# A change to a kernel

A Trainium2 kernel in raw Bass. Each change is traced through the code before it is run; then its result is given, and at the end why.

## The inputs

From the reference program:

~~~python
kernel_name = 'mk_recurrent_d2_jaxref_r8_3e0e69'
~~~

The reference program's inputs, by name, type and shape:

~~~text
L0_attn_x: float32 [8, 512, 128]
L0_attn_Wq: float32 [128, 128]
L0_attn_bq: float32 [128]
L0_attn_Wk: float32 [128, 128]
L0_attn_bk: float32 [128]
L0_attn_Wv: float32 [128, 128]
L0_attn_bv: float32 [128]
L0_attn_Wo: float32 [128, 128]
L0_attn_bo: float32 [128]
L0_ffn_ln_w: float32 [128]
L0_ffn_ln_b: float32 [128]
L0_ffn_router_w: float32 [128, 8]
L0_ffn_gate_w: float32 [8, 128, 256]
L0_ffn_up_w: float32 [8, 128, 256]
L0_ffn_down_w: float32 [8, 256, 128]
L0_ffn_sh_gate: float32 [128, 256]
L0_ffn_sh_up: float32 [128, 256]
L0_ffn_sh_down: float32 [256, 128]
L1_attn_W_in: float32 [128, 256]
L1_attn_conv_w: float32 [256, 1, 4]
L1_attn_conv_b: float32 [256]
L1_attn_W_x: float32 [256, 40]
L1_attn_W_dt: float32 [8, 256]
L1_attn_b_dt: float32 [256]
L1_attn_A_log: float32 [256, 16]
L1_attn_D: float32 [256]
L1_attn_W_out: float32 [256, 128]
L1_ffn_w_gate: int32 [384, 128]
L1_ffn_w_up: int32 [384, 128]
L1_ffn_w_down: int32 [128, 384]
~~~

## The kernel

This version passes the check below. Parts that the changes do not touch are left out, as marked.

~~~python
import concourse.bass as bass
from concourse import mybir
from contextlib import ExitStack
def attention_moe_mamba_ffn(nc, t, out):
    fp32 = mybir.dt.float32
    i32 = mybir.dt.int32
    u32 = mybir.dt.uint32
    ALU = mybir.AluOpType
    ACT = mybir.ActivationFunctionType
    X = mybir.AxisListType.X
    ds = bass.ds
    P = 128
    NB, L, D = t["x"].shape
    TPB = L // P
    NT = NB * TPB
    NE = t["router"].shape[1]
    I = t["gate"].shape[2]
    KI = I // P
    SLOT_TILES = NT + NE
    LN_EPS = 1e-5
    DI = t["W_in"].shape[1]
# ... lines 22 to 31 left out
    with ctx:
        def sb(name, shape, dt=fp32):
            return ctx.enter_context(nc.sbuf_tensor(name, shape, dt))
        def sem(name):
            return ctx.enter_context(nc.semaphore(name))
        xs_dram = nc.dram_tensor("xs_dram", [SLOT_TILES * P, D], fp32, kind="Internal").ap()
        ys_dram = nc.dram_tensor("ys_dram", [SLOT_TILES * P, D], fp32, kind="Internal").ap()
        bt_dram = nc.dram_tensor("bt_dram", [NB, NS, L], fp32, kind="Internal").ap()
        x_all = sb("x_all", [P, NT, D])
        res_all = sb("res_all", [P, NT, D])
        xnT_all = sb("xnT_all", [P, NB * L])
        nfT_all = sb("nfT_all", [P, NB * L])
        nf_all = sb("nf_all", [P, NT, D])
        vo_all = sb("vo_all", [P, NT, D])
        attn_all = sb("attn_all", [P, NT, D])
        const = sb("const", [P, t["const"].shape[1]])
        psum = ctx.enter_context(nc.psum_tensor("psum", [P, 8, 512], fp32))
        stats = sb("stats", [P, NT, 6])
# ... lines 50 to 54 left out
        W_dt = sb("W_dt", [P, DI])
        b_dt = sb("b_dt", [P, KH])
        A = sb("A", [P, KH, NS])
# ... lines 58 to 65 left out
        def sb(name, shape, dt=fp32):
            return layer0.enter_context(nc.sbuf_tensor(name, shape, dt))
# ... lines 68 to 73 left out
        Wv = sb("Wv", [P, D])
        WoT = sb("WoT", [P, D])
        Wvo = sb("Wvo", [P, D])
        vobias = sb("vobias", [P, D])
        cols = sb("cols", [P, 5])
        rows = sb("rows", [P, 3, D])
        router = sb("router", [P, NE])
        ident = const[:, 0:P]
        lower = const[:, P:2 * P]
        ones = const[:, 2 * P:3 * P]
        thr = const[:, 3 * P:3 * P + NT]
        slot_tile = const[:, 3 * P + NT:3 * P + NT + SLOT_TILES]
        eidx = const[:, 3 * P + NT + SLOT_TILES:3 * P + NT + SLOT_TILES + NE]
        bank = [psum[:, i, :] for i in range(8)]
        s_passed = sem("waits_passed")
        def alone(eng):
            eng.sem_inc(s_passed, 1)
        s_w = sem("weights_loaded")
        s_we = sem("attention_and_expert_weights_loaded")
        s_lw = sem("layer1_weights_loaded")
        s_x = [sem(f"x_loaded_{i}") for i in range(NB)]
        mean_r = sb("mean_r", [P, NT])
        rstd1 = sb("rstd1", [P, NT])
# ... lines 97 to 103 stand in the diff
            link(nc.vector.tensor_tensor(mean, me, mo, ALU.add))
            link(nc.vector.tensor_scalar(mean, mean, 0.5, None, ALU.mult))
            link(nc.vector.tensor_tensor(tmp, me, mo, ALU.subtract))
            link(nc.vector.tensor_tensor(tmp, tmp, tmp, ALU.mult))
            link(nc.vector.tensor_tensor(var, st[:, :, 2], st[:, :, 5], ALU.add))
            link(nc.vector.tensor_scalar(var, var, 1.0 / D, None, ALU.mult))
            link(nc.vector.scalar_tensor_tensor(var, tmp, 0.25, var, ALU.mult, ALU.add))
# ... lines 111 to 140 stand in the diff
                for b in range(NB):
                    sp.dma_start(x_all[:, b * TPB:(b + 1) * TPB, :],
                                 t["x"][b].rearrange("(j p) d -> p j d", p=P)).then_inc(s_x[b], 16)
                sp.wait_ge(s_w, 16 * 12)
                for dst, src in [(WqT[:, :], t["WqT"]), (WkT[:, :], t["WkT"]),
                                 (shgu[:, 0:I], t["sh_gate"]), (shgu[:, I:2 * I], t["sh_up"]),
                                 (shdown[:, :, :], t["sh_down"].rearrange("(k p) h -> p k h", p=P)),
                                 (gu[:, :, 0:I], t["gate"].rearrange("e h i -> h e i")),
                                 (gu[:, :, I:2 * I], t["up"].rearrange("e h i -> h e i")),
                                 (down[:, :, :, :], t["down"].rearrange("e (k p) h -> p e k h", p=P))]:
                    sp.dma_start(dst, src).then_inc(s_we, 16)
                sp.wait_ge(s_zero, 1)
                z4 = xs_dram.rearrange("(a p r) d -> a p (r d)", a=4, p=P)
# ... lines 154 to 159 stand in the diff
                         (router[:, :], t["router"])]
                loads += [(cols[:, i:i + 1], t[n].rearrange("(p a) -> p a", a=1))
                          for i, n in enumerate(("bq", "bk", "ln_w", "ln_b", "bv"))]
                loads += [(rows[:, i, :], t[n].rearrange("(a d) -> a d", a=1).to_broadcast([P, D]))
# ... lines 164 to 227 stand in the diff
                def link(ins):
# ... lines 229 to 348 stand in the diff
                link(nc.vector.tensor_tensor_scan(cum[:, :, :].rearrange("p e j -> p (e j)"),
                                                  cnt[:, :, :].rearrange("p e j -> p (e j)"),
                                                  cnt[:, :, :].rearrange("p e j -> p (e j)"),
                                                  0.0, ALU.add, ALU.bypass))
                link(nc.vector.tensor_tensor(slot[:, :, :], tot[:, :, None].to_broadcast([P, NE, NT]),
                                             thr[:, None, :].to_broadcast([P, NE, NT]), ALU.is_gt))
                link(nc.vector.tensor_reduce(ntile[:, :], slot[:, :, :], X, ALU.add))
                link(nc.vector.tensor_tensor_scan(tend[:, :], ntile[:, :], ntile[:, :], 0.0, ALU.add, ALU.bypass))
                link(nc.vector.tensor_tensor(base[:, :], tend[:, :], ntile[:, :], ALU.subtract))
                link(nc.vector.tensor_scalar(base[:, :], base[:, :], float(P), None, ALU.mult))
                link(nc.vector.tensor_tensor(base[:, :], base[:, :], cum[:, :, NT - 1], ALU.subtract))
# ... lines 360 to 373 left out
        with ExitStack() as ph:
            def sb3(name, shape, dt=fp32):
                return ph.enter_context(nc.sbuf_tensor(name, shape, dt))
            q_w = sb3("q_w", [P, L])
            k_w = sb3("k_w", [P, L])
            T2 = sb3("T2", [P, 2, L])
            T1 = sb3("T1", [P, 2, L])
            U = sb3("U", [P, L])
            W = sb3("W", [P, 2, L])
            PR = sb3("PR", [P, 2, L])
            PT = sb3("PT", [P, 2, TPB, P])
            wmax = sb3("wmax", [P, TPB])
            nbias = sb3("nbias", [P, TPB])
            rsum = sb3("rsum", [P, TPB])
            rinv = sb3("rinv", [P, TPB])
# ... lines 389 to 403 stand in the diff
            block = ph.enter_context(nc.Block())
            @block.gpsimd
# ... lines 406 to 426 stand in the diff
                    pe.wait_ge(S["shh"], at(b, "shh", 0))
                    nc.tensor.matmul(bank[5], WqT[:, :], xnT_all[:, ds(b * L, L)], start=True, stop=True)\
                        .then_inc(S["q_ps"], 1)
                    nc.tensor.matmul(bank[6], WkT[:, :], xnT_all[:, ds(b * L, L)], start=True, stop=True)\
                        .then_inc(S["k_ps"], 1)
                def scores(b, j):
                    if j == 0:
                        pe.wait_ge(S["q_sb"], at(b, "q_sb", 1))
                        pe.wait_ge(S["k_sb"], at(b, "k_sb", 1))
                    pe.wait_ge(S["u"], at(b, "u", j + 1 - 2))
                    nc.tensor.matmul(bank[j % 2], q_w[:, j * P:(j + 1) * P], k_w[:, :], start=True, stop=True)\
                        .then_inc(S["s_ps"], 1)
                def round_(b, more):
# ... lines 440 to 454 left out
                    def values(j):
                        w("pT_sb", j + 1)
                        if j == 0:
                            w("attn", 0)
                        for c in range(TPB):
                            ins = nc.tensor.matmul(bank[4][:, j * P:(j + 1) * P], PT[:, j % 2, c, :],
                                                   vo_all[:, ds(b * TPB + c, 1), :],
                                                   start=(c == 0), stop=(c == TPB - 1))
                        ins.then_inc(S["o_ps"], 1)
# ... lines 464 to 497 left out
            def _(act):
                def keys(b):
                    act.wait_ge(S["k_ps"], at(b, "k_ps", 1))
                    act.wait_ge(S["s_ps"], at(b, "s_ps", 0))
                    nc.scalar.activation(k_w[:, :], bank[6], ACT.Identity, bias=cols[:, 1:2]).then_inc(S["k_sb"], 1)
                def round_(b, more):
                    def w(n, c):
                        act.wait_ge(S[n], at(b, n, c))
                    def tanhs(j):
                        w("s_ps", j + 1)
                        w("u", j + 1 - 2)
                        nc.scalar.activation(T2[:, j % 2, :], bank[j % 2], ACT.Tanh, scale=0.5).then_inc(S["t2"], 1)
                        w("w", j + 1 - 2)
                        nc.scalar.activation(T1[:, j % 2, :], bank[j % 2], ACT.Tanh).then_inc(S["t1"], 1)
                    def probs(j):
# ... lines 513 to 516 left out
                        nc.scalar.activation(PR[:, j % 2, :], W[:, j % 2, :], ACT.Exp, bias=nbias[:, j:j + 1],
                                             scale=0.1, accum_out=rsum[:, j:j + 1]).then_inc(S["p"], 1)
                    def turned(j):
                        w("pT_ps", j + 1)
                        w("o_ps", j + 1 - 2)
                        nc.scalar.activation(PT[:, j % 2, :, :], bank[2 + j % 2].rearrange("p (c s) -> p c s", s=P),
                                             ACT.Copy).then_inc(S["pT_sb"], 1)
                    def shared(k):
                        w("shg_ps", k + 1)
                        w("sha", k)
                        nc.scalar.activation(sht[:, :], bank[5], ACT.Tanh, scale=0.5).then_inc(S["sht"], 1)
# ... lines 528 to 548 left out
            def _(dve):
                def attended(b):
                    dve.wait_ge(S["rinv"], at(b, "rinv", 1))
                    dve.wait_ge(S["o_ps"], at(b, "o_ps", TPB))
                    nc.vector.tensor_tensor(attn_all[:, ds(b * TPB, TPB), :],
                                            bank[4].rearrange("p (j d) -> p j d", d=D),
                                            rinv[:, :, None].to_broadcast([P, TPB, D]), ALU.mult).then_inc(S["attn"], 1)
                def queries(b):
                    dve.wait_ge(S["q_ps"], at(b, "q_ps", 1))
                    dve.wait_ge(S["s_ps"], at(b, "s_ps", 0))
                    nc.vector.tensor_scalar(q_w[:, :], bank[5], cols[:, 0:1], None, ALU.add).then_inc(S["q_sb"], 1)
                def round_(b, first, more):
                    def w(n, c):
                        dve.wait_ge(S[n], at(b, n, c))
                    def theta(j):
# ... lines 564 to 571 left out
                        nc.vector.scalar_tensor_tensor(W[:, j % 2, :], T1[:, j % 2, :], 1.5, U[:, :],
                                                       ALU.mult, ALU.add).then_inc(S["w"], 1)
                        w("w", j + 1)
                        w("nb", j + 1 - TPB)
                        nc.vector.tensor_reduce(wmax[:, j:j + 1], W[:, j % 2, :], X, ALU.max).then_inc(S["mx"], 1)
# ... lines 577 to 600 left out
                    nc.vector.tensor_tensor(res_all[:, ds(b * TPB, TPB), :], res_all[:, ds(b * TPB, TPB), :],
                                            bank[7].rearrange("p (j d) -> p j d", d=D), ALU.add).then_inc(S["res"], 1)
                    w("p", TPB)
                    w("attn", 0)
                    nc.vector.reciprocal(rinv[:, :], rsum[:, :]).then_inc(S["rinv"], 1)
# ... lines 606 to 611 left out
        with ExitStack() as ph:
            def sb4(name, shape, dt=fp32):
                return ph.enter_context(nc.sbuf_tensor(name, shape, dt))
# ... lines 615 to 624 left out
            S = {n: sem("p4_" + n) for n in names}
            s_in = [sem(f"p4_slots_loaded_{i}") for i in range(UN)]
            s_out = [sem(f"p4_slots_stored_{i}") for i in range(UN)]
            gu_flat = gu[:, :, :].rearrange("p e i -> p (e i)")
            down_flat = down[:, :, :, :].rearrange("p e k d -> p (e k d)")
            def at(r, n, c):
                return (r + 1) * names[n] + c
            def slots(dram, r, u):
                return dram[ds((r * UN + u) * P, P), :]
            block = ph.enter_context(nc.Block())
            @block.sync
            def _(sp):
                for u in range(UN):
                    sp.dma_start(xs_t[:, u, :], slots(xs_dram, 0, u)).then_inc(s_in[u], 16)
# ... lines 639 to 653 left out
                with sp.Fori(0, ROUNDS - 1) as r:
                    for u in range(UN):
                        sp.wait_ge(S["xT_ps"], at(r, "xT_ps", u + 1))
                        sp.dma_start(xs_t[:, u, :], slots(xs_dram, r + 1, u)).then_inc(s_in[u], 16)
# ... lines 658 to 665 left out
            def _(pool):
                for n, per in names.items():
                    pool.sem_inc(S[n], per)
                for u in range(UN):
                    pool.sem_inc(s_out[u], 16)
            @block.tensor
            def _(pe):
                def turn_x(r, u):
                    pe.wait_ge(s_in[u % UN], 16 * (r + u // UN + 1))
                    pe.wait_ge(S["xT"], at(r, "xT", u + 1 - 2))
                    nc.tensor.transpose(bank[u % 2][:, 0:P], xs_t[:, u % UN, :], ident).then_inc(S["xT_ps"], 1)
# ... lines 677 to 730 left out
            def _(act):
                def x_out(r, u):
                    act.wait_ge(S["xT_ps"], at(r, "xT_ps", u + 1))
                    act.wait_ge(S["gu_ps"], at(r, "gu_ps", u + 1 - 2))
                    nc.scalar.activation(xT[:, u % 2, :], bank[u % 2][:, 0:P], ACT.Copy).then_inc(S["xT"], 1)
                def tanh(r, u):
                    act.wait_ge(S["gu_ps"], at(r, "gu_ps", u + 1))
                    act.wait_ge(S["ha"], at(r, "ha", u + 1 - 2))
                    nc.scalar.activation(th[:, u % 2, :], bank[2 + u % 2][:, 0:I], ACT.Tanh, scale=0.5)\
                        .then_inc(S["th"], 1)
                x_out(0, 0)
                x_out(0, 1)
                with act.Fori(0, ROUNDS - 1) as r:
                    for u in range(UN):
                        tanh(r, u)
                        x_out(r, u + 2)
                for u in range(UN):
                    tanh(ROUNDS - 1, u)
                    if u + 2 < UN:
                        x_out(ROUNDS - 1, u + 2)
            @block.vector
            def _(dve):
                def hidden(r, u):
                    dve.wait_ge(S["th"], at(r, "th", u + 1))
                    dve.wait_ge(S["hm"], at(r, "hm", u))
                    nc.vector.scalar_tensor_tensor(ha[:, :], th[:, u % 2, :], 1.0, bank[2 + u % 2][:, 0:I],
                                                   ALU.add, ALU.mult).then_inc(S["ha"], 1)
# ... lines 758 to 781 left out
        with ExitStack() as ph:
            def sb5(name, shape, dt=fp32):
                return ph.enter_context(nc.sbuf_tensor(name, shape, dt))
            NQ = 2 * TPB
            moe_w = sb5("moe_w", [P, 2, TPB, D])
            pos_w = sb5("pos_w5", [P, 2, TPB], u32)
# ... lines 788 to 799 left out
            s_diag = sem("p5_tap_diagonals")
            s_taps = sem("p5_taps_ps")
            s_pw = [sem(f"p5_pos_ready_{i}") for i in range(2)]
            s_moe = [sem(f"p5_gathered_{i}") for i in range(2)]
            s_amin = sem("p5_A_bounded")
            s_aexp = sem("p5_A_exp")
            names = {n: 2 for n in ("gp", "gt", "gg", "sg", "x1", "xn", "xT_ps", "xT")}
            names |= {"bn": 1, "mv": 7, "var": 1, "std": 1, "rs": 1}
            S = {n: sem("p5_" + n) for n in names}
            def at(r, n, c):
                return (r + 1) * names[n] + c
            block = ph.enter_context(nc.Block())
            @block.gpsimd
            def _(pool):
                for n, per in names.items():
                    pool.sem_inc(S[n], per)
                with pool.Fori(0, NB // 2) as r:
                    for i in range(2):
                        pool.wait_ge(S["gp"], at(r, "gp", i + 1 - 2))
                        nc.gpsimd.tensor_copy(pos_w[:, i, :], pos[:, ds((r * 2 + i) * TPB, TPB)]).then_inc(s_pw[i], 1)
                        pool.wait_ge(s_pw[i], r + 1)
                        alone(pool)
                        for j in range(TPB):
                            pool.indirect_dma_start(
                                moe_w[:, i, j, :], None, ys_dram,
                                bass.IndirectOffsetOnAxis(ap=pos_w[:, i, j:j + 1], axis=0)).then_inc(s_moe[i], 16)
            @block.tensor
            def _(pe):
                pe.wait_ge(s_diag, 1)
                for h in range(KH):
                    for k in range(TAPS):
                        ins = nc.tensor.matmul(bank[2 + h][:, k * P:(k + 1) * P], ones, tapdiag[:, h, k, :],
                                               start=True, stop=True)
                ins.then_inc(s_taps, 1)
                with pe.Fori(0, NB // 2) as r:
                    for i in range(2):
                        pe.wait_ge(S["xn"], at(r, "xn", i + 1))
                        pe.wait_ge(S["xT"], at(r, "xT", i + 1 - 2))
                        for j in range(TPB):
                            ins = nc.tensor.transpose(bank[i][:, j * P:(j + 1) * P], xn1[:, i, j, :], ident)
                        ins.then_inc(S["xT_ps"], 1)
            @block.scalar
            def _(act):
                act.wait_ge(s_amin, 1)
                nc.scalar.activation(A[:, :, :], A[:, :, :], ACT.Exp).then_inc(s_aexp, 1)
                def turned(r, i):
                    act.wait_ge(S["xT_ps"], at(r, "xT_ps", i + 1))
                    nc.scalar.activation(xn1T_all[:, ds((r * 2 + i) * L, L)], bank[i], ACT.Copy).then_inc(S["xT"], 1)
                def round_(r, first):
                    for i in range(2):
                        act.wait_ge(S["gp"], at(r, "gp", i + 1))
                        act.wait_ge(S["gg"], at(r, "gg", i + 1 - 2))
                        nc.scalar.activation(gt[:, i, :], gp[:, i, :], ACT.Tanh, scale=0.5).then_inc(S["gt"], 1)
# ... lines 853 to 855 left out
                    act.wait_ge(S["var"], at(r, "var", 1))
                    act.wait_ge(S["rs"], at(r, "rs", 0))
                    nc.scalar.activation(std1[:, :], var1[:, :], ACT.Sqrt).then_inc(S["std"], 1)
# ... lines 859 to 864 left out
            def _(dve):
# ... lines 866 to 889 left out
                def norm(r):
                    dve.wait_ge(S["std"], at(r, "std", 1))
                    nc.vector.reciprocal(rs1[:, :], std1[:, :]).then_inc(S["rs"], 1)
                    dve.wait_ge(S["rs"], at(r, "rs", 1))
                    for i in range(2):
                        dve.wait_ge(S["xT_ps"], at(r, "xT_ps", i + 1 - 2))
# ... lines 896 to 899 left out
                        ins.then_inc(S["xn"], 1)
# ... lines 901 to 922 left out
                    def link(ins):
                        n[0] += 1
                        ins.then_inc(S["mv"], 1)
                        dve.wait_ge(S["mv"], at(r, "mv", n[0]))
                    mean_var(dve, link, mean1[:, :], var1[:, :], tmp1[:, :], st_w)
                    nc.vector.tensor_scalar(var1[:, :], var1[:, :], LN_EPS, None, ALU.add).then_inc(S["var"], 1)
# ... lines 929 to 946 left out
        with ExitStack() as ph:
            def sb6(name, shape, dt=fp32):
                return ph.enter_context(nc.sbuf_tensor(name, shape, dt))
            NP = NS // 2
# ... lines 951 to 955 left out
            def B_pair(q):
                half = Bbc if q < NP // 2 else Bbc2
# ... lines 958 to 989 left out
            def at(b, n, c):
                return (b + 2) * names[n] + c
# ... lines 992 to 1002 left out
            block = ph.enter_context(nc.Block())
            @block.sync
            def _(sp):
# ... lines 1006 to 1027 left out
            def _(pool):
# ... lines 1029 to 1093 left out
            def _(pe):
# ... lines 1095 to 1178 left out
            def _(act):
                act.wait_ge(s_set, 1)
                def decays(b, p, q):
                    if q == 0:
                        act.wait_ge(S["delta"], at(b, "delta", 1))
                    for h in range(KH):
                        i = 2 * q + h
                        act.wait_ge(S["scan"], at(b, "scan", i + 1 - RA))
                        for k in range(2):
                            ins = nc.scalar.activation(dA[:, i % RA, k, 1:L], delta[:, p, h, 1:L], ACT.Exp,
                                                       scale=A[:, h, 2 * q + k:2 * q + k + 1])
# ... lines 1190 to 1270 left out
            def _(dve):
# ... lines 1272 to 1372 left out
~~~

## The check

Each version is built for the chip and then run in the instruction-level simulator with its race detector on. The run must end, and the outputs must be finite and agree with the reference within bounds. A version can fail by a data race, a semaphore race, a deadlock, NaN or inf, wrong values, a read of memory that it has not written, or a refusal by the build. The simulator fills memory that was never written with NaN and refuses most reads of bytes that still belong to an earlier tile.

## Change 1, to the kernel above

~~~diff
--- before.py
+++ after.py
@@ -97,7 +97,6 @@
         rstd12 = sb("rstd12", [P, NT])
         score = sb("score", [P, NT])
         pos = sb("pos", [P, NT], u32)
-        logits = sb("logits", [P, NT, NE])
         guoff = sb("guoff", [P, SLOT_TILES], i32)
         def mean_var(dve, link, mean, var, tmp, st):
             me, mo = st[:, :, 1], st[:, :, 4]
@@ -111,30 +110,52 @@
         with ExitStack() as ph:
             def sb1(name, shape, dt=fp32):
                 return ph.enter_context(nc.sbuf_tensor(name, shape, dt))
-            var = sb1("var", [P, NT])
+            sumsq = sb1("sumsq", [P, NT])
             tmp = sb1("tmp", [P, NT])
-            std = sb1("std", [P, NT])
-            xn_w = sb1("xn_w", [P, TPB, D])
-            z_w = sb1("z_w", [P, TPB, D])
-            zw_w = sb1("zw_w", [P, TPB, D])
-            xnT_w = sb1("xnT_w", [P, L])
-            nfT_w = sb1("nfT_w", [P, L])
+            dif = sb1("dif", [P, NT])
+            std = sb1("std", [P, 2, NT])
+            eps = sb1("eps", [P, 1])
+            z_w = sb1("z_w", [P, 2, TPB, D])
             zeros = sb1("zeros", [P, SLOT_TILES * D // 4])
             bvb = sb1("bvb", [P, P])
-            names = {"xn_done": 1, "z_done": 1, "xT_ps": 1, "zT_ps": 1, "xnT_w_done": 1, "nfT_w_done": 1,
-                     "vo_ps": 1, "logit_ps": 1, "vo_done": 1, "logit_done": 1, "xnT_copied": 1,
-                     "xn_copied": 1, "nfT_copied": 1, "zw": 1, "nf": 1}
-            S = {n: sem("p1_" + n) for n in names}
+            top = sb1("top", [P, NT])
+            half = sb1("half", [P, NT])
+            eq = sb1("eq", [P, NT, NE])
+            first = sb1("first", [P, NT])
+            onehot = sb1("onehot", [P, NE, NT])
+            cnt = sb1("cnt", [P, NE, NT])
+            cum = sb1("cum", [P, NE, NT])
+            big = sb1("big", [P, SLOT_TILES, NE])
+            tot = sb1("tot", [P, NE])
+            ntile = sb1("ntile", [P, NE])
+            tend = sb1("tend", [P, NE])
+            base = sb1("base", [P, NE])
+            slot = sb1("slot", [P, NE, NT])
+            posf = sb1("posf", [P, NT])
+            exf = sb1("exf", [P, SLOT_TILES])
+            S = {n: sem("p1_" + n) for n in
+                 ("xn", "z", "xT_ps", "zT_ps", "xnT", "nfT", "vo_ps", "vo", "logit_ps", "top", "half", "score",
+                  "nf_ps", "xs")}
             s_dve = sem("p1_dve_step")
-            s_var = sem("p1_var_ready")
+            s_var = sem("p1_variance_ready")
             s_std = sem("p1_std_ready")
+            s_eps = sem("p1_eps_set")
+            s_rs = sem("p1_rstd_ready")
             s_zero = sem("p1_zeros_ready")
             s_zd = sem("p1_slots_zeroed")
+            s_ones = sem("p1_bv_ones")
             s_bvb = sem("p1_bv_broadcast")
             s_wvo = sem("p1_wvo_ps")
             s_wvo_sb = sem("p1_wvo_sb")
-            def at(b, n, c=1):
-                return (b + 1) * names[n] + c
+            s_vob = sem("p1_vo_bias_ready")
+            s_oh = sem("p2_onehot_ready")
+            s_cnt = sem("p2_counts_ps")
+            bX, bZ, bV, bN, bL = (0, 1), (2, 3), 4, (5, 7), 6
+            def tiles(b):
+                return range(b * TPB, (b + 1) * TPB)
+            def cols4(i):
+                return slice((i % TPB) * P, (i % TPB + 1) * P)
+            logit = bank[bL][:, 0:NT * NE].rearrange("p (j e) -> p j e", e=NE)
             block = ph.enter_context(nc.Block())
             @block.sync
             def _(sp):
@@ -154,6 +175,72 @@
                 for a in range(4):
                     sp.dma_start(z4[a], zeros[:, :]).then_inc(s_zd, 16)
                 sp.wait_ge(s_zd, 64)
+            @block.gpsimd
+            def _(pool):
+                nc.gpsimd.memset(eps[:, :], LN_EPS).then_inc(s_eps, 1)
+                nc.gpsimd.memset(bvb[:, :], 1.0).then_inc(s_ones, 1)
+                nc.gpsimd.memset(zeros[:, :], 0.0).then_inc(s_zero, 1)
+                nc.gpsimd.memset(W_dt[:, :], 0.0)
+                pool.wait_ge(s_ones, 1)
+                pool.wait_ge(s_w, 16 * 12)
+                nc.gpsimd.tensor_scalar(bvb[:, :], bvb[:, :], cols[:, 4:5], None, ALU.mult).then_inc(s_bvb, 1)
+            @block.tensor
+            def _(pe):
+                def turn_x(b):
+                    pe.wait_ge(S["xn"], b + 1)
+                    if b >= 2:
+                        pe.wait_ge(S["xnT"], b + 1 - 2)
+                    for i in tiles(b):
+                        ins = nc.tensor.transpose(bank[bX[b % 2]][:, cols4(i)], res_all[:, i, :], ident)
+                    ins.then_inc(S["xT_ps"], 1)
+                def turn_z(b):
+                    pe.wait_ge(S["z"], b + 1)
+                    if b >= 2:
+                        pe.wait_ge(S["nfT"], b + 1 - 2)
+                    for i in tiles(b):
+                        ins = nc.tensor.transpose(bank[bZ[b % 2]][:, cols4(i)], z_w[:, b % 2, i % TPB, :], ident)
+                    ins.then_inc(S["zT_ps"], 1)
+                def values(b):
+                    pe.wait_ge(S["xnT"], b + 1)
+                    if b:
+                        pe.wait_ge(S["vo"], b)
+                    for i in tiles(b):
+                        ins = nc.tensor.matmul(bank[bV][:, cols4(i)], xnT_all[:, i * P:(i + 1) * P], Wvo[:, :],
+                                               start=True, stop=True)
+                    ins.then_inc(S["vo_ps"], 1)
+                def route(b):
+                    pe.wait_ge(S["nfT"], b + 1)
+                    if b:
+                        pe.wait_ge(S["top"], b)
+                    for i in tiles(b):
+                        ins = nc.tensor.matmul(logit[:, i, :], nfT_all[:, i * P:(i + 1) * P], router[:, :],
+                                               start=True, stop=True)
+                    ins.then_inc(S["logit_ps"], 1)
+                def turn_back(b):
+                    if b >= 2:
+                        pe.wait_ge(S["xs"], b + 1 - 2)
+                    for i in tiles(b):
+                        ins = nc.tensor.transpose(bank[bN[b % 2]][:, cols4(i)], nfT_all[:, i * P:(i + 1) * P], ident)
+                    ins.then_inc(S["nf_ps"], 1)
+                pe.wait_ge(s_w, 16 * 12)
+                nc.tensor.matmul(bank[bN[1]][:, 0:D], Wv[:, :], WoT[:, :], start=True, stop=True)
+                pe.wait_ge(s_bvb, 1)
+                nc.tensor.matmul(bank[bV][:, 0:D], bvb[:, :], WoT[:, :], start=True, stop=True).then_inc(s_wvo, 1)
+                for b in range(NB + 1):
+                    if b < NB:
+                        turn_x(b)
+                        turn_z(b)
+                    if b == 0:
+                        pe.wait_ge(s_wvo_sb, 1)
+                        pe.wait_ge(s_vob, 1)
+                        continue
+                    values(b - 1)
+                    route(b - 1)
+                    turn_back(b - 1)
+                pe.wait_ge(s_oh, 1)
+                oh = onehot[:, :, :].rearrange("p e j -> p (e j)")
+                nc.tensor.matmul(bank[0][:, 0:NE * NT], ones, oh, start=True, stop=True)
+                nc.tensor.matmul(bank[1][:, 0:NE * NT], lower, oh, start=True, stop=True).then_inc(s_cnt, 1)
             @block.scalar
             def _(act):
                 loads = [(const[:, :], t["const"]), (Wv[:, :], t["Wv"]), (WoT[:, :], t["WoT"]),
@@ -164,64 +251,43 @@
                           for i, n in enumerate(("bo", "ln_w", "ln_b"))]
                 for dst, src in loads:
                     act.dma_start(dst, src).then_inc(s_w, 16)
+                def turned_x(b):
+                    act.wait_ge(S["xT_ps"], b + 1)
+                    nc.scalar.activation(xnT_all[:, b * L:(b + 1) * L], bank[bX[b % 2]], ACT.Copy).then_inc(S["xnT"], 1)
+                def turned_z(b):
+                    act.wait_ge(S["zT_ps"], b + 1)
+                    nc.scalar.activation(nfT_all[:, b * L:(b + 1) * L], bank[bZ[b % 2]], ACT.Identity,
+                                         bias=cols[:, 3:4], scale=cols[:, 2:3]).then_inc(S["nfT"], 1)
+                def half_scores(b):
+                    act.wait_ge(S["top"], b + 1)
+                    nc.scalar.activation(half[:, b * TPB:(b + 1) * TPB], top[:, b * TPB:(b + 1) * TPB], ACT.Tanh,
+                                         scale=0.5).then_inc(S["half"], 1)
+                def scaled(b):
+                    act.wait_ge(S["score"], b + 1)
+                    act.wait_ge(S["nf_ps"], b + 1)
+                    for i in tiles(b):
+                        ins = nc.scalar.activation(nf_all[:, i, :], bank[bN[b % 2]][:, cols4(i)], ACT.Copy,
+                                                   scale=score[:, i:i + 1])
+                    ins.then_inc(S["xs"], 1)
+                act.wait_ge(s_eps, 1)
                 act.wait_ge(s_var, 1)
-                nc.scalar.activation(std[:, :], var[:, :], ACT.Sqrt).then_inc(s_std, 1)
+                nc.scalar.activation(std[:, 0, :], sumsq[:, :], ACT.Sqrt, bias=eps[:, 0:1], scale=1.0 / D)\
+                    .then_inc(s_std, 1)
+                act.wait_ge(s_wvo, 1)
+                nc.scalar.activation(Wvo[:, :], bank[bN[1]][:, 0:D], ACT.Copy).then_inc(s_wvo_sb, 1)
                 act.wait_ge(s_var, 2)
-                nc.scalar.activation(tmp[:, :], var[:, :], ACT.Sqrt).then_inc(s_std, 1)
-                act.wait_ge(s_w, 16 * 12)
-                with act.Fori(0, NB) as b:
-                    act.wait_ge(S["xT_ps"], at(b, "xT_ps"))
-                    act.wait_ge(S["vo_ps"], at(b, "vo_ps", 0))
-                    act.wait_ge(S["xnT_copied"], at(b, "xnT_copied", 0))
-                    nc.scalar.activation(xnT_w[:, :], bank[0], ACT.Copy).then_inc(S["xnT_w_done"], 1)
-                    act.wait_ge(S["zT_ps"], at(b, "zT_ps"))
-                    act.wait_ge(S["logit_ps"], at(b, "logit_ps", 0))
-                    act.wait_ge(S["nfT_copied"], at(b, "nfT_copied", 0))
-                    nc.scalar.activation(nfT_w[:, :], bank[1], ACT.Identity, bias=cols[:, 3:4],
-                                         scale=cols[:, 2:3]).then_inc(S["nfT_w_done"], 1)
-                    act.wait_ge(S["nfT_w_done"], at(b, "nfT_w_done"))
-                    nc.scalar.activation(nfT_all[:, ds(b * L, L)], nfT_w[:, :], ACT.Copy).then_inc(S["nfT_copied"], 1)
-            @block.gpsimd
-            def _(pool):
-                nc.gpsimd.memset(zeros[:, :], 0.0).then_inc(s_zero, 1)
-                nc.gpsimd.memset(W_dt[:, :], 0.0)
-                for n, per in names.items():
-                    pool.sem_inc(S[n], per)
-                with pool.Fori(0, NB) as b:
-                    pool.wait_ge(S["xn_done"], at(b, "xn_done"))
-                    nc.gpsimd.tensor_copy(res_all[:, ds(b * TPB, TPB), :], xn_w[:, :, :]).then_inc(S["xn_copied"], 1)
-                    pool.wait_ge(S["xnT_w_done"], at(b, "xnT_w_done"))
-                    nc.gpsimd.tensor_copy(xnT_all[:, ds(b * L, L)], xnT_w[:, :]).then_inc(S["xnT_copied"], 1)
-            @block.tensor
-            def _(pe):
-                pe.wait_ge(s_w, 16 * 12)
-                nc.tensor.matmul(bank[4][:, 0:D], Wv[:, :], WoT[:, :], start=True, stop=True)
-                pe.wait_ge(s_bvb, 1)
-                nc.tensor.matmul(bank[4][:, D:2 * D], bvb[:, :], WoT[:, :], start=True, stop=True).then_inc(s_wvo, 1)
-                pe.wait_ge(s_wvo_sb, 1)
-                with pe.Fori(0, NB) as b:
-                    pe.wait_ge(S["xn_done"], at(b, "xn_done"))
-                    pe.wait_ge(S["xnT_w_done"], at(b, "xnT_w_done", 0))
-                    for j in range(TPB):
-                        ins = nc.tensor.transpose(bank[0][:, j * P:(j + 1) * P], xn_w[:, j, :], ident)
-                    ins.then_inc(S["xT_ps"], 1)
-                    pe.wait_ge(S["z_done"], at(b, "z_done"))
-                    pe.wait_ge(S["nfT_w_done"], at(b, "nfT_w_done", 0))
-                    for j in range(TPB):
-                        ins = nc.tensor.transpose(bank[1][:, j * P:(j + 1) * P], z_w[:, j, :], ident)
-                    ins.then_inc(S["zT_ps"], 1)
-                    pe.wait_ge(S["xnT_w_done"], at(b, "xnT_w_done"))
-                    pe.wait_ge(S["vo_done"], at(b, "vo_done", 0))
-                    for j in range(TPB):
-                        ins = nc.tensor.matmul(bank[2][:, j * P:(j + 1) * P], xnT_w[:, j * P:(j + 1) * P], Wvo[:, :],
-                                               start=True, stop=True)
-                    ins.then_inc(S["vo_ps"], 1)
-                    pe.wait_ge(S["nfT_w_done"], at(b, "nfT_w_done"))
-                    pe.wait_ge(S["logit_done"], at(b, "logit_done", 0))
-                    for j in range(TPB):
-                        ins = nc.tensor.matmul(bank[3][:, j * NE:(j + 1) * NE], nfT_w[:, j * P:(j + 1) * P],
-                                               router[:, :], start=True, stop=True)
-                    ins.then_inc(S["logit_ps"], 1)
+                nc.scalar.activation(std[:, 1, :], tmp[:, :], ACT.Sqrt, bias=eps[:, 0:1], scale=1.0 / D)\
+                    .then_inc(s_std, 1)
+                for b in range(NB):
+                    turned_x(b)
+                    turned_z(b)
+                    if b >= 1:
+                        half_scores(b - 1)
+                    if b >= 2:
+                        scaled(b - 2)
+                half_scores(NB - 1)
+                scaled(NB - 2)
+                scaled(NB - 1)
             @block.vector
             def _(dve):
                 n = [0]
@@ -229,120 +295,80 @@
                     n[0] += 1
                     ins.then_inc(s_dve, 1)
                     dve.wait_ge(s_dve, n[0])
+                def norms(b):
+                    dve.wait_ge(s_rs, 1)
+                    for i in tiles(b):
+                        ins = nc.vector.tensor_scalar(res_all[:, i, :], x_all[:, i, :], mean_r[:, i:i + 1],
+                                                      rstd1[:, i:i + 1], ALU.subtract, ALU.mult)
+                    ins.then_inc(S["xn"], 1)
+                def norms2(b):
+                    dve.wait_ge(s_rs, 2)
+                    if b >= 2:
+                        dve.wait_ge(S["zT_ps"], b + 1 - 2)
+                    for i in tiles(b):
+                        ins = nc.vector.tensor_scalar(z_w[:, b % 2, i % TPB, :], x_all[:, i, :], mean_r[:, i:i + 1],
+                                                      rstd12[:, i:i + 1], ALU.subtract, ALU.mult)
+                    ins.then_inc(S["z"], 1)
+                def values(b):
+                    dve.wait_ge(S["vo_ps"], b + 1)
+                    nc.vector.tensor_tensor(vo_all[:, b * TPB:(b + 1) * TPB, :],
+                                            bank[bV].rearrange("p (j d) -> p j d", d=D),
+                                            vobias[:, None, :].to_broadcast([P, TPB, D]), ALU.add).then_inc(S["vo"], 1)
+                def tops(b):
+                    dve.wait_ge(S["logit_ps"], b + 1)
+                    nc.vector.tensor_reduce(top[:, b * TPB:(b + 1) * TPB], logit[:, b * TPB:(b + 1) * TPB, :], X, ALU.max)\
+                        .then_inc(S["top"], 1)
+                def scores(b):
+                    dve.wait_ge(S["half"], b + 1)
+                    nc.vector.tensor_scalar(score[:, b * TPB:(b + 1) * TPB], half[:, b * TPB:(b + 1) * TPB], 0.5, 0.5,
+                                            ALU.mult, ALU.add).then_inc(S["score"], 1)
                 for b in range(NB):
                     dve.wait_ge(s_x[b], 16)
-                    for j in range(TPB):
-                        ins = nc.vector.bn_stats(stats[:, b * TPB + j, :], x_all[:, b * TPB + j, :])
+                    for i in tiles(b):
+                        ins = nc.vector.bn_stats(stats[:, i, :], x_all[:, i, :])
                 link(ins)
-                mean_var(dve, link, mean_r[:, :], var[:, :], tmp[:, :], stats)
-                nc.vector.tensor_copy(rstd12[:, :], var[:, :])
-                link(nc.vector.tensor_scalar(std[:, :], var[:, :], 1.0, None, ALU.mult))
-                link(nc.vector.tensor_scalar(var[:, :], var[:, :], LN_EPS, None, ALU.add))
-                nc.vector.tensor_copy(rstd1[:, :], var[:, :]).then_inc(s_var, 1)
+                me, mo = stats[:, :, 1], stats[:, :, 4]
+                nc.vector.tensor_tensor(dif[:, :], me, mo, ALU.subtract)
+                nc.vector.tensor_tensor(mean_r[:, :], me, mo, ALU.add)
+                link(nc.vector.tensor_tensor(sumsq[:, :], stats[:, :, 2], stats[:, :, 5], ALU.add))
+                nc.vector.tensor_scalar(mean_r[:, :], mean_r[:, :], 0.5, None, ALU.mult)
+                link(nc.vector.tensor_tensor(dif[:, :], dif[:, :], dif[:, :], ALU.mult))
+                nc.vector.scalar_tensor_tensor(sumsq[:, :], dif[:, :], 0.25 * D, sumsq[:, :], ALU.mult, ALU.add)\
+                    .then_inc(s_var, 1)
                 dve.wait_ge(s_std, 1)
-                link(nc.vector.reciprocal(rstd1[:, :], std[:, :]))
-                link(nc.vector.tensor_tensor(var[:, :], rstd1[:, :], rstd1[:, :], ALU.mult))
-                link(nc.vector.tensor_tensor(var[:, :], var[:, :], rstd12[:, :], ALU.mult))
-                nc.vector.tensor_scalar(var[:, :], var[:, :], LN_EPS, None, ALU.add).then_inc(s_var, 1)
+                nc.vector.reciprocal(rstd1[:, :], std[:, 0, :]).then_inc(s_rs, 1)
+                norms(0)
+                link(nc.vector.tensor_tensor(tmp[:, :], rstd1[:, :], rstd1[:, :], ALU.mult))
+                dve.wait_ge(s_var, 1)
+                nc.vector.tensor_tensor(tmp[:, :], tmp[:, :], sumsq[:, :], ALU.mult).then_inc(s_var, 1)
+                dve.wait_ge(s_wvo, 1)
+                nc.vector.tensor_tensor(vobias[:, :], bank[bV][:, 0:D], rows[:, 0, :], ALU.add).then_inc(s_vob, 1)
                 dve.wait_ge(s_std, 2)
-                link(nc.vector.reciprocal(tmp[:, :], tmp[:, :]))
-                link(nc.vector.tensor_tensor(rstd12[:, :], tmp[:, :], rstd1[:, :], ALU.mult))
-                dve.wait_ge(s_w, 16 * 12)
-                link(nc.vector.memset(bvb[:, :], 1.0))
-                nc.vector.tensor_scalar(bvb[:, :], bvb[:, :], cols[:, 4:5], None, ALU.mult).then_inc(s_bvb, 1)
-                dve.wait_ge(s_wvo, 1)
-                nc.vector.tensor_copy(Wvo[:, :], bank[4][:, 0:D])
-                link(nc.vector.tensor_tensor(vobias[:, :], bank[4][:, D:2 * D], rows[:, 0, :], ALU.add))
-                dve.sem_inc(s_wvo_sb, 1)
-                def norms(b):
-                    dve.wait_ge(S["xT_ps"], at(b, "xT_ps", 0))
-                    dve.wait_ge(S["xn_copied"], at(b, "xn_copied", 0))
-                    for j in range(TPB):
-                        ins = nc.vector.tensor_scalar(xn_w[:, j, :], x_all[:, ds(b * TPB + j, 1), :],
-                                                      mean_r[:, ds(b * TPB + j, 1)], rstd1[:, ds(b * TPB + j, 1)],
-                                                      ALU.subtract, ALU.mult)
-                    ins.then_inc(S["xn_done"], 1)
-                    dve.wait_ge(S["zT_ps"], at(b, "zT_ps", 0))
-                    dve.wait_ge(S["zw"], at(b, "zw", 0))
-                    for j in range(TPB):
-                        ins = nc.vector.tensor_scalar(z_w[:, j, :], x_all[:, ds(b * TPB + j, 1), :],
-                                                      mean_r[:, ds(b * TPB + j, 1)], rstd12[:, ds(b * TPB + j, 1)],
-                                                      ALU.subtract, ALU.mult)
-                    ins.then_inc(S["z_done"], 1)
-                    dve.wait_ge(S["z_done"], at(b, "z_done"))
-                    dve.wait_ge(S["nf"], at(b, "nf", 0))
-                    nc.vector.tensor_tensor(zw_w[:, :, :], z_w[:, :, :], rows[:, 1:2, :].to_broadcast([P, TPB, D]),
-                                            ALU.mult).then_inc(S["zw"], 1)
-                    dve.wait_ge(S["zw"], at(b, "zw"))
-                    nc.vector.tensor_tensor(nf_all[:, ds(b * TPB, TPB), :], zw_w[:, :, :],
-                                            rows[:, 2:3, :].to_broadcast([P, TPB, D]), ALU.add).then_inc(S["nf"], 1)
-                def values_logits(b):
-                    dve.wait_ge(S["vo_ps"], at(b, "vo_ps"))
-                    nc.vector.tensor_tensor(vo_all[:, ds(b * TPB, TPB), :],
-                                            bank[2].rearrange("p (j d) -> p j d", d=D),
-                                            vobias[:, None, :].to_broadcast([P, TPB, D]), ALU.add)\
-                        .then_inc(S["vo_done"], 1)
-                    dve.wait_ge(S["logit_ps"], at(b, "logit_ps"))
-                    nc.vector.tensor_copy(logits[:, ds(b * TPB, TPB), :],
-                                          bank[3][:, 0:TPB * NE].rearrange("p (j e) -> p j e", e=NE))\
-                        .then_inc(S["logit_done"], 1)
-                norms(0)
-                with dve.Fori(1, NB) as b:
+                link(nc.vector.reciprocal(rstd12[:, :], std[:, 1, :]))
+                nc.vector.tensor_tensor(rstd12[:, :], rstd12[:, :], rstd1[:, :], ALU.mult).then_inc(s_rs, 1)
+                norms2(0)
+                dve.wait_ge(s_vob, 1)
+                for b in range(1, NB):
                     norms(b)
-                    values_logits(b - 1)
-                values_logits(NB - 1)
-        with ExitStack() as ph:
-            def sb2(name, shape, dt=fp32):
-                return ph.enter_context(nc.sbuf_tensor(name, shape, dt))
-            top = sb2("top", [P, NT])
-            eq = sb2("eq", [P, NT, NE])
-            first = sb2("first", [P, NT])
-            onehot = sb2("onehot", [P, NE, NT])
-            cnt = sb2("cnt", [P, NE, NT])
-            cum = sb2("cum", [P, NE, NT])
-            big = sb2("big", [P, SLOT_TILES, NE])
-            tot = sb2("tot", [P, NE])
-            ntile = sb2("ntile", [P, NE])
-            tend = sb2("tend", [P, NE])
-            base = sb2("base", [P, NE])
-            slot = sb2("slot", [P, NE, NT])
-            posf = sb2("posf", [P, NT])
-            exf = sb2("exf", [P, SLOT_TILES])
-            s_oh = sem("p2_onehot_ready")
-            s_cnt = sem("p2_counts_ps")
-            s_top = sem("p2_top_ready")
-            s_tanh = sem("p2_tanh_ready")
-            s_dve2 = sem("p2_dve_step")
-            block = ph.enter_context(nc.Block())
-            @block.tensor
-            def _(pe):
-                pe.wait_ge(s_oh, 1)
-                oh = onehot[:, :, :].rearrange("p e j -> p (e j)")
-                nc.tensor.matmul(bank[0][:, 0:NE * NT], ones, oh, start=True, stop=True)
-                nc.tensor.matmul(bank[1][:, 0:NE * NT], lower, oh, start=True, stop=True).then_inc(s_cnt, 1)
-            @block.scalar
-            def _(act):
-                act.wait_ge(s_top, 1)
-                nc.scalar.activation(score[:, :], top[:, :], ACT.Tanh, scale=0.5).then_inc(s_tanh, 1)
-            @block.vector
-            def _(dve):
-                n = [0]
-                def link(ins):
-                    n[0] += 1
-                    ins.then_inc(s_dve2, 1)
-                    dve.wait_ge(s_dve2, n[0])
-                link(nc.vector.tensor_reduce(top[:, :], logits[:, :, :], X, ALU.max))
-                link(nc.vector.tensor_tensor(eq[:, :, :], logits[:, :, :],
-                                             top[:, :, None].to_broadcast([P, NT, NE]), ALU.is_equal))
-                dve.sem_inc(s_top, 1)
+                    norms2(b)
+                    if b >= 2:
+                        values(b - 2)
+                        tops(b - 2)
+                    if b >= 3:
+                        scores(b - 3)
+                for b in (NB - 2, NB - 1):
+                    values(b)
+                    tops(b)
+                    scores(b - 1)
+                dve.wait_ge(S["top"], NB)
+                link(nc.vector.tensor_tensor(eq[:, :, :], logit, top[:, :, None].to_broadcast([P, NT, NE]), ALU.is_equal))
+                scores(NB - 1)
                 link(nc.vector.tensor_tensor(eq[:, :, :], eq[:, :, :],
                                              eidx[:, None, :].to_broadcast([P, NT, NE]), ALU.mult))
                 link(nc.vector.tensor_reduce(first[:, :], eq[:, :, :], X, ALU.min))
                 link(nc.vector.tensor_tensor(onehot[:, :, :], first[:, None, :].to_broadcast([P, NE, NT]),
                                              eidx[:, :, None].to_broadcast([P, NE, NT]), ALU.is_equal))
                 dve.sem_inc(s_oh, 1)
-                dve.wait_ge(s_tanh, 1)
-                nc.vector.tensor_scalar(score[:, :], score[:, :], 0.5, 0.5, ALU.mult, ALU.add)
                 dve.wait_ge(s_cnt, 1)
                 link(nc.vector.tensor_copy(cnt[:, :, :], bank[0][:, 0:NE * NT].rearrange("p (e j) -> p e j", e=NE)))
                 link(nc.vector.tensor_reduce(tot[:, :], cnt[:, :, :], X, ALU.add))
@@ -389,15 +415,11 @@
             sht = sb3("sht", [P, L])
             sha = sb3("sha", [P, L])
             shh = sb3("shh", [P, KI, L])
-            xs_w = sb3("xs_w", [P, 2, TPB, D])
-            pos_w = sb3("pos_w", [P, 2, TPB], u32)
             names = {"q_ps": 1, "k_ps": 1, "q_sb": 1, "k_sb": 1, "s_ps": TPB, "t2": TPB, "t1": TPB, "u": TPB,
                      "w": TPB, "mx": TPB, "nb": TPB, "p": TPB, "pT_ps": TPB, "pT_sb": TPB, "o_ps": TPB,
                      "rinv": 1, "attn": 1, "shg_ps": KI, "sht": KI, "sha": KI, "shh": KI, "shd_ps": 1, "res": 1}
             S = {n: sem("p3_" + n) for n in names}
-            s_xs = [sem(f"p3_xs_ready_{i}") for i in range(2)]
-            s_pw = [sem(f"p3_pos_ready_{i}") for i in range(2)]
-            s_sc = [sem(f"p3_scattered_{i}") for i in range(2)]
+            s_sc = sem("p3_scattered")
             s_cr = sem("p3_credits_given")
             def at(b, n, c):
                 return (b + 1) * names[n] + c
@@ -406,21 +428,10 @@
             def _(pool):
                 for n, per in names.items():
                     pool.sem_inc(S[n], per)
-                with pool.Fori(0, NB // 2) as b2:
-                    for i in range(2):
-                        nc.gpsimd.tensor_copy(pos_w[:, i, :], pos[:, ds((b2 * 2 + i) * TPB, TPB)]).then_inc(s_pw[i], 1)
-                        nc.gpsimd.tensor_tensor(xs_w[:, i, :, :], nf_all[:, ds((b2 * 2 + i) * TPB, TPB), :],
-                                                score[:, ds((b2 * 2 + i) * TPB, TPB), None]
-                                                .to_broadcast([P, TPB, D]), ALU.mult).then_inc(s_xs[i], 1)
-                        pool.wait_ge(s_pw[i], b2 + 1)
-                        pool.wait_ge(s_xs[i], b2 + 1)
-                        alone(pool)
-                        for j in range(TPB):
-                            pool.indirect_dma_start(
-                                xs_dram, bass.IndirectOffsetOnAxis(ap=pos_w[:, i, j:j + 1], axis=0),
-                                xs_w[:, i, j, :], None).then_inc(s_sc[i], 16)
-                    for i in range(2):
-                        pool.wait_ge(s_sc[i], (b2 + 1) * 16 * TPB)
+                for i in range(NT):
+                    pool.indirect_dma_start(xs_dram, bass.IndirectOffsetOnAxis(ap=pos[:, i:i + 1], axis=0),
+                                            nf_all[:, i, :], None).then_inc(s_sc, 16)
+                pool.wait_ge(s_sc, NT * 16)
             @block.tensor
             def _(pe):
                 def queries_keys(b):
~~~

### Trace

1. Hunks in order.
 - `logits` is removed.
 - Phase 1 buffers change: `sumsq`, `dif`, a two-slot `std` and `z_w`, and `eps` arrive. The phase 2 buffers move in, and banks are renamed: X 0/1, Z 2/3, V 4, N 5/7, L 6.
 - A new Pool block sets `eps`, `bvb`, `zeros` and `W_dt`.
 - A new PE block unrolls over batches and adds `turn_back`.
 - ACT writes `xnT_all`, `nfT_all`, `half` and the scaled `nf_all`.
 - DVE gets new statistics, norms, tops and scores, and reads logits straight from PSUM.
 - The separate phase 2 block goes.
 - Phase 3 loses `xs_w`, `pos_w` and their semaphores. Pool scatters `nf_all` by `pos`, counted on `s_sc`.

2. Startup: can it close a cycle? The `loads` list has const, Wv, WoT and router (4), then 5 cols and 3 rows, so 12 and `16 * 12` agree. Pool waits `s_ones` 1 and `s_w` 192, scales `bvb` and raises `s_bvb`. PE waits `s_w`, writes bank 7, waits `s_bvb`, writes bank 4 and raises `s_wvo`. ACT does its first Sqrt after `s_eps` and `s_var` 1, then waits `s_wvo`. DVE reaches `s_var` 2 after `norms(0)`, needing only `s_std` 1. ACT then gives `s_std` 2, and DVE gives `s_rs` 2 and `norms2(0)`. PE passes `turn_x(0)`, `turn_z(0)` and the two setup waits. No cycle.

3. Statistics. `dif` and the `mean_r` sum precede a linked `sumsq`. The Trainium skill says VectorE's queue is strict FIFO but that the drain does not make a same-engine read-after-write safe, so the waits matter. `link` waits on the last of the three instructions, leaving no unwaited neighbour. `dif*dif` is linked too before the read into `sumsq`. The halved `mean_r` is issued before that link. The value is (M2a + M2b + 0.25·D·dif²), divided by D through `scale=1.0 / D`, plus `eps`: the old variance plus epsilon. The second one is var·rstd1² + eps, as before. `rstd1` is waited by `s_rs` 1 in `norms(0)` before it is squared. `tmp` is linked, `sumsq` is covered by `dve.wait_ge(s_var, 1)`, and the reciprocal of `std[:, 1, :]` is linked. No stale read remains.

4. Constants read without a direct `s_w` wait: DVE reads `rows` after `s_wvo`, and ACT reads `cols` after `s_wvo`. PE raised `s_wvo` only after its own `s_w` wait, so the order holds through PE. DVE's `eidx` and `thr` reads come later still. Closed.

5. First trips. PE b=0 does turn_x(0), turn_z(0). PE b=1 waits `xn` 2 and `z` 2, given by DVE b=1. DVE `norms2(1)` has no ring wait. Then PE runs `values(0)` on `xnT` 1, `route(0)` on `nfT` 1, and `turn_back(0)`. DVE b=2 does `norms(2)`, `norms2(2)` on `zT_ps` 1, `values(0)` and `tops(0)`. ACT b=1 does `turned_x(1)`, `turned_z(1)`, then `half_scores(0)` on `top` 1, which DVE b=2 supplies without needing ACT b=2.

6. Middle trip k. ACT k's `half_scores(k-1)` needs DVE trip k+1's `tops(k-1)`. That needs PE trip k's `route(k-1)`, which needs `nfT` k (ACT trip k-1) and `top` k-1 (DVE trip k). ACT k's `scaled(k-2)` needs `scores(k-2)` in DVE trip k+1, which needs `half` k-1 from ACT k-1, and `nf_ps` k-1 from PE trip k-1. PE trip k-1's `turn_back(k-2)` waits `xs` k-3, from `scaled(k-4)` in ACT trip k-2. Every edge points backward. No deadlock here.

7. Last trips. The DVE loop ends with `values(NB-3)` and `scores(NB-4)`; the tail gives values and tops for NB-2 and NB-1 with scores NB-3 and NB-2, then `scores(NB-1)`. ACT's loop ends at `half_scores(NB-2)` and `scaled(NB-3)`; the tail finishes the rest. PE's trip NB does `values(NB-1)`, `route(NB-1)`, and `turn_back(NB-1)` on `xs` NB-2. ACT's `scaled(NB-3)` gives that once DVE's tail has run `scores(NB-3)`. Each index is covered once, and the waits can be met.

8. PSUM banks: does any bank have two engines at once?
 - Bank 0/1: `turn_x(b)` waits `xnT` b-1, so `turned_x(b-2)` has finished.
 - Bank 2/3: the same through `nfT`.
 - Bank 4: `values(b)` waits `vo` b, and the first waits `s_vob`.
 - Bank 5/7: `turn_back(b)` waits `xs` b-1; bank 7's Wvo read is finished by `s_wvo_sb`.
 - Bank 6: `route(b)` waits `top` b, and `tops(b)` waits `logit_ps` b+1.
 - The counts into banks 0 and 1 follow PE's wait on `xnT` NB in `values(NB-1)`.
 
 All closed.

9. Do later `start=True` matmuls in bank 6 destroy earlier logits, now that `eq` reads all NT·NE columns at the end? The Trainium skill's PSUM page says the flag clears bits over the bank, not data, and unwritten bytes keep their values. No group accumulates across instructions, so the logits survive. Width: `bank[0][:, 0:NE * NT]` already fits one bank, so bank 6 does too.

10. SBUF hazards. `z_w[:, b % 2]` is rewritten after `zT_ps` b-1, so `turn_z(b-2)` has read it. `turn_back` reads `nfT_all` after `route`'s wait on `nfT` b+1. `top`, `half` and `score` use disjoint slices, each under its own semaphore. The final `eq` waits `top` NB. Its in-place multiply follows a link. `res_all` replaces the copy of `xn_w` and holds the same numbers.

11. Values and operands. `nfT_all` is w·z + b, transposed back through PE in fp32, then multiplied by `score[:, i:i + 1]`. The old Pool product was nf·score, so the scattered rows agree. A per-partition scale on ACTIVATE is legal by the ScalarE page, and `scaled` writes SBUF. Pool touches only SBUF; `cols[:, 4:5]` is a [P,1] scalar. `eq` has one PSUM input, within VectorE's limit of one.

12. Phase 3 scatter. `pos` and `nf_all` are completed in the earlier block. Dropping `alone(pool)` goes with dropping the waits before the DMA; Pool's neighbours there are only `sem_inc`s. `s_sc` totals NT·16 and is waited only at that total, so no partial count can satisfy it. The scatters are mutually unordered, but the old loop also had up to 2·TPB in flight to distinct rows. Descriptor volume grows to NT·128 rows. Seven resident arrays of NT·D·4 bytes bound NT well below 60 for D=128, so the rows stay under 8000, against rings of 16 partitions × 16 KiB at 16 bytes each, 16384 entries. Not a hang on these figures. The lines that form `pos` are left out and unchanged.

13. Space and semaphores. About 10 KiB of phase 1 windows go, against 4 KiB for `z_w` and a few KiB of routing buffers; phase 3 shrinks. Phase 1 to 3 semaphores apart from p3's names and `s_cr` fall from 34 to 29. No remaining printed use of a removed name appears.

14. Weighing: no fault was found. The riskiest new access is the whole-bank read of `logit` at `eq`; `dve.wait_ge(S["top"], NB)` and the earlier `logit_ps` waits close it. Next is the unpaced scatter, bounded above. The forecast is a pass, with residual doubt in the omitted position lines and builder rules for ACT Copy with a tensor scale.

Verdict before the run: it passes the check (chance of passing: 85 in 100).

### Result

The version passed the check. It also gave the right result on a Trainium2 chip.

## Why change 1 passed

A near version failed with a data race:

~~~text
PsumBankConflict: PSUM bank conflict (core 0): PE WRITE(psum) and the earlier DVE READ(psum) both use PSUM bank 6, partitions 0-31, and nothing orders them: the earlier instruction is DVE instruction #70 and engine PE is only synchronized with DVE instructions through #69.
Prior Instruction I-527 : DVE TensorReduce wait:S[p1_logit_ps]>=1 out=[dt.float32@top_set:[[32, 128], [1, 4]]] in=[dt.float32@psum_set+3072:[[4096, 128], [8, 4], [1, 8]]] op=AluOpType.max axis=AxisListType.X  update:S[p1_top]++1
[cut]
~~~

From that version to this one (the hunks that bear on the fault; 5 others are left out):

~~~diff
--- before.py
+++ after.py
@@ -208,4 +211,6 @@
                 def route(b):
                     pe.wait_ge(S["nfT"], b + 1)
+                    if b:
+                        pe.wait_ge(S["top"], b)
                     for i in tiles(b):
                         ins = nc.tensor.matmul(logit[:, i, :], nfT_all[:, i * P:(i + 1) * P], router[:, :],
~~~

The easiest place to break is PSUM bank 6. `route(b)` writes `logit[:, i, :]` from PE while `tops(b-1)` may still be reading its own columns of that bank on DVE. The columns differ, yet the PSUM page says two engines on one bank and quadrant collide even at disjoint columns.

In this version `if b: pe.wait_ge(S["top"], b)` in `route` keeps them apart. `tops(b-1)` raises `S["top"]` to b when its reduce completes, so `route(b)` starts only after that read. The other direction is held by `dve.wait_ge(S["logit_ps"], b + 1)`.

The near version lacks that wait. Its message names bank 6 and a DVE TensorReduce with `wait:S[p1_logit_ps]>=1` and `update:S[p1_top]++1`, which is `tops(0)`. The PE instruction is not printed; it is likely a matmul of `route(1)`. PE is synchronized with DVE only through #69, likely the add in `values(0)`, which PE meets through `S["vo"]`; the reduce is #70, one past it. The five other hunks that differ are not printed here; the added wait on `S["top"]` is enough to order the reduce that the message names before the later PE write to bank 6. The deciding rule stands in the PSUM page and the message; the passing version also ran correctly on the chip.

The trace in hindsight. The forecast was right. Step 8 decided it: "`route(b)` waits `top` b" is exactly the line whose absence gave the near version its conflict.

Step 6 is false in "Every edge points backward": ACT trip k waits on `tops(k-1)` in DVE trip k+1. No cycle follows, since that DVE trip needs ACT only through trip k-1.

Step 14 is false in "whole-bank read of `logit`": the message's stride 32 for `top` gives NT 32 and its inner count 8 gives NE, so `eq` reads 256 of 512 columns.

The result settles the ACT Copy with a tensor scale and the unpaced scatter for this run. Step 12 rested on left-out lines for `pos`.

To carry over. When PSUM results of several batches are kept in one bank and a second engine reads finished batches early, check that each later TensorE write to that bank waits for that reader's completion, even where the columns are disjoint.
